# A change to a kernel

A Trainium2 kernel in Tile for eight cores. Each change is traced through the code before it is run; then its result is given, and at the end why.

## The kernel

This version passes the check below.

~~~python
import concourse.bass as bass
from concourse import mybir
from concourse.libnrt import (
    PhysicalAddress,
    get_dma_mask_from_physical,
    logical_to_physical_core_id,
)
BF = mybir.dt.bfloat16
F32 = mybir.dt.float32
U32 = mybir.dt.uint32
ACT = mybir.ActivationFunctionType
ALU = mybir.AluOpType
AX = mybir.AxisListType
ET = mybir.EngineType
MESH = ("core_a", "core_b", "hbm")
def input_shard_spec():
    return {"x": (MESH, None, None), "ctx_768": (MESH, None, None)}
def run(tasks):
    now, done, ready = 0.0, {}, {}
    live = list(tasks)
    while live:
        best = None
        for i, (name, gen, deps) in enumerate(live):
            if any(d not in done for d in deps):
                continue
            r = max([ready.get(name, 0.0)] + [done[d] for d in deps])
            key = (max(r, now), i)
            if best is None or key < best[0]:
                best = (key, i)
        (t, _), i = best
        name, gen, deps = live[i]
        try:
            pe, lat = next(gen)
            now = t + pe
            ready[name] = now + lat
        except StopIteration:
            done[name] = ready.get(name, now)
            live.pop(i)
def kernel(tc, ins, outs):
    nc = tc.nc
    x, ctx = ins["x"], ins["ctx_768"]
    out = outs[0]
    B, S, D, M, C, E, H = 4, 256, 256, 77, 192, 16, 128
    NT = 8
    RG = [list(range(8))]
    with (
        tc.sbuf_pool(name="const", bufs=1) as cp,
        tc.sbuf_pool(name="act", bufs=1) as ap_,
        tc.sbuf_pool(name="work", bufs=2) as wp,
    ):
        xs = ap_.tile([128, NT, D], BF, name="xs")
        ctxs = ap_.tile([M, B, C], BF, name="ctxs")
        recv = ap_.tile([128, 8, NT, D], BF, name="recv")
        ob = ap_.tile([128, NT, D], BF, name="ob")
        wq = cp.tile([128, 2, 512], BF, name="wq")
        wk = cp.tile([128, 2, 512], BF, name="wk")
        wv = cp.tile([128, 2, 512], BF, name="wv")
        wo = cp.tile([128, 4, D], BF, name="wo")
        bo = cp.tile([128, D], BF, name="bo")
        gx = cp.tile([128, 1], BF, name="gx")
        gf = cp.tile([128, 1], BF, name="gf")
        wg = cp.tile([E, D], BF, name="wg")
        w1 = cp.tile([128, E, 2, 256], BF, name="w1")
        w2 = cp.tile([128, E, D], BF, name="w2")
        ws1 = cp.tile([128, 2, 512], BF, name="ws1")
        ws2 = cp.tile([128, 2, D], BF, name="ws2")
        xv = x.rearrange("b (t p) d -> p (b t) d", p=128)
        def load_x(b):
            nc.sync.dma_start(out=xs[:, 2 * b : 2 * b + 2, :], in_=xv[:, 2 * b : 2 * b + 2, :])
        def load_kv(eng, w, n):
            eng.dma_start(out=w[:, 0, :], in_=ins[n][0:128, :])
            eng.dma_start(out=w[0:64, 1, :], in_=ins[n][128:192, :])
        warm = cp.tile([128, 1], F32, name="warm")
        nc.vector.memset(warm[:], 0.0)
        load_x(0)
        nc.scalar.dma_start(out=ctxs[:], in_=ctx.rearrange("b m c -> m b c"))
        nc.scalar.activation(warm[:], warm[:], ACT.Exp)
        load_kv(nc.sync, wk, "L0_xattn_Wk")
        nc.scalar.dma_start(out=wq[:], in_=ins["L0_xattn_Wq"].rearrange("(k p) n -> p k n", p=128))
        for b in range(1, B):
            load_x(b)
        load_kv(nc.sync, wv, "L0_xattn_Wv")
        nc.gpsimd.dma_start(out=gx[:], in_=ins["g_xattn"][None, :].to_broadcast([128, 1]))
        nc.gpsimd.dma_start(out=gf[:], in_=ins["g_ffn"][None, :].to_broadcast([128, 1]))
        nc.gpsimd.dma_start(out=bo[:], in_=ins["L0_xattn_bout"][None, :].to_broadcast([128, D]))
        nc.sync.dma_start(out=wg[:], in_=ins["L0_ffn_Wg"][:, :])
        nc.sync.dma_start(out=wo[:], in_=ins["L0_xattn_Wout"].rearrange("(k p) n -> p k n", p=128))
        nc.sync.dma_start(out=ws1[:], in_=ins["L0_ffn_Ws1"].rearrange("(k p) n -> p k n", p=128))
        nc.sync.dma_start(out=ws2[:], in_=ins["L0_ffn_Ws2"].rearrange("(k p) n -> p k n", p=128))
        for q in range(4):
            es = slice(4 * q, 4 * q + 4)
            nc.sync.dma_start(out=w1[:, es], in_=ins["L0_ffn_W1"][es].rearrange("e (k p) n -> p e k n", p=128))
            nc.sync.dma_start(out=w2[:, es], in_=ins["L0_ffn_W2"][es].rearrange("e p n -> p e n"))
        xnT = ap_.tile([128, 2, NT * 128], BF, name="xnT")
        xn2T = ap_.tile([128, 2, NT * 128], BF, name="xn2T")
        ctxT = ap_.tile([128, 2, B * M], BF, name="ctxT")
        kT = ap_.tile([128, 4, B * M], BF, name="kT")
        vs = ap_.tile([M, B, 8, 65], BF, name="vs")
        cwb = ap_.tile([128, B, E, 256], BF, name="cwb")
        lg = ap_.tile([128, NT, E], F32, name="lg")
        mx = ap_.tile([128, NT, 8], F32, name="mx")
        mi = ap_.tile([128, NT, 8], U32, name="mi")
        negms = [ap_.tile([128, 2, 128], BF, name=f"negm{b}") for b in range(B)]
        qT = ap_.tile([128, 4, NT * 128], BF, name="qT")
        wgT = ap_.tile([128, 2, E], F32, name="wgT")
        cwT = ap_.tile([E, NT * 128], BF, name="cwT")
        ident = cp.tile([128, 128], BF, name="ident")
        identf = cp.tile([128, 128], F32, name="identf")
        sel = cp.tile([128, 4, M], BF, name="sel")
        bt = cp.tile([128, D], F32, name="bt")
        xb = ap_.tile([128, NT, D], F32, name="xb")
        mhalf = cp.tile([128, 2], F32, name="mhalf")
        iota = cp.tile([128, E], F32, name="iota")
        tgx = cp.tile([128, 1], F32, name="tgx")
        tgf = cp.tile([128, 1], F32, name="tgf")
        nc.vector.memset(ident[:], 1.0)
        nc.vector.memset(mhalf[:], -0.5)
        nc.gpsimd.affine_select(
            out=ident[:], in_=ident[:], pattern=[[-1, 128]], compare_op=ALU.is_equal,
            fill=0.0, base=0, channel_multiplier=1,
        )
        nc.vector.memset(sel[:], 1.0)
        for t in negms:
            nc.vector.memset(t[:], 0.0)
        nc.vector.memset(vs[:, :, :, 64:65], 1.0)
        def late_consts():
            for r in (slice(0, 64), slice(64, 128)):
                nc.gpsimd.affine_select(
                    out=sel[r], in_=sel[r], pattern=[[-1, 4], [0, M]], compare_op=ALU.is_equal,
                    fill=0.0, base=0, channel_multiplier=1,
                )
            nc.gpsimd.tensor_copy(identf[:], ident[:])
            nc.gpsimd.iota(iota[:], pattern=[[1, E]], base=0, channel_multiplier=0,
                           allow_small_or_imprecise_dtypes=True)
        dram = nc.dram_tensor("cw_scratch", [B, E, 256], BF)
        with (
            tc.collective(replica_groups=RG, shared_outs=[recv[:]], sems=B) as cc,
            tc.psum_pool(name="ps", bufs=1) as pp,
        ):
            def bank(shape, dt, name):
                return pp.tile(shape, dt, tag="mm", bufs=6, name=name)
            def stats(src, t0, n, tag):
                st = wp.tile([128, n, 6], F32, tag="st" + tag, bufs=4)
                mv = wp.tile([128, n, 2], F32, tag="mv" + tag, bufs=4)
                rs = wp.tile([128, n], F32, tag="rs" + tag, bufs=4)
                for i in range(n):
                    nc.vector.bn_stats(st[:, i, :], src[:, t0 + i, :])
                for i in range(n):
                    nc.vector.bn_aggr(mv[:, i, :], st[:, i, :])
                nc.vector.tensor_scalar(rs[:], mv[:, :, 1], 1e-5, None, ALU.add)
                nc.gpsimd.tensor_tensor(rs[:], rs[:], mhalf[:, 0:n], ALU.pow)
                return mv, rs
            def norm1(b):
                mv, rs = stats(xs, 2 * b, 2, "a")
                yield
                xn = wp.tile([128, 2, D], BF, tag="xn", bufs=4)
                for i in range(2):
                    nc.vector.tensor_scalar(xn[:, i, :], xs[:, 2 * b + i, :], mv[:, i, 0:1], rs[:, i : i + 1], ALU.subtract, ALU.mult)
                yield xn
            def context():
                for b in range(B):
                    tp = bank([128, 2, 128], BF, "tpc")
                    nc.tensor.transpose(tp[:, 0, 0:M], ctxs[:, b, 0:128], ident[0:M, 0:M])
                    nc.tensor.transpose(tp[0:64, 1, 0:M], ctxs[:, b, 128:192], ident[0:M, 0:M])
                    nc.scalar.copy(ctxT[:, 0, b * M : (b + 1) * M], tp[:, 0, 0:M])
                    nc.scalar.copy(ctxT[0:64, 1, b * M : (b + 1) * M], tp[0:64, 1, 0:M])
                yield 0.6, 0.6
                for c in range(4):
                    ps = bank([128, 512], F32, "psk")
                    nc.tensor.matmul(ps[:, 0 : B * M], lhsT=wk[:, 0, c * 128 : (c + 1) * 128], rhs=ctxT[:, 0, :], start=True, stop=False)
                    nc.tensor.matmul(ps[:, 0 : B * M], lhsT=wk[0:64, 1, c * 128 : (c + 1) * 128], rhs=ctxT[0:64, 1, :], start=False, stop=True)
                    nc.scalar.activation(kT[:, c, :], ps[:, 0 : B * M], ACT.Copy, scale=0.125)
                    yield 0.4, 0.0
            def values(b):
                ps = bank([128, 512], F32, "psv")
                nc.tensor.matmul(ps[0:M, :], lhsT=ctxT[:, 0, b * M : (b + 1) * M], rhs=wv[:, 0, :], start=True, stop=False)
                nc.tensor.matmul(ps[0:M, :], lhsT=ctxT[0:64, 1, b * M : (b + 1) * M], rhs=wv[0:64, 1, :], start=False, stop=True)
                nc.scalar.copy(vs[:, b, :, 0:64], ps[0:M, :].rearrange("p (h d) -> p h d", d=64))
            def gate_weights():
                tpg = bank([128, 2, 128], BF, "tpg")
                for k in range(2):
                    nc.tensor.transpose(tpg[:, k, 0:E], wg[:, k * 128 : (k + 1) * 128], ident[0:E, 0:E])
                nc.scalar.copy(wgT[:], tpg[:, :, 0:E])
            state = {}
            def scores(b, xn):
                tok = slice(b * 256, (b + 1) * 256)
                cm = slice(b * M, (b + 1) * M)
                tp = bank([128, 2, 256], BF, "tpx")
                for i in range(2):
                    for k in range(2):
                        nc.tensor.transpose(tp[:, k, i * 128 : (i + 1) * 128], xn[:, i, k * 128 : (k + 1) * 128], ident[:])
                nc.scalar.copy(xnT[:, :, tok], tp[:])
                yield 0.3, 0.9
                for c2 in range(2):
                    ps = bank([128, 2, 256], F32, "psq")
                    for j in range(2):
                        c = 2 * c2 + j
                        for k in range(2):
                            nc.tensor.matmul(ps[:, j, :], lhsT=wq[:, k, c * 128 : (c + 1) * 128], rhs=xnT[:, k, tok], start=(k == 0), stop=(k == 1))
                    (nc.scalar.copy, nc.vector.tensor_copy)[c2](qT[:, 2 * c2 : 2 * c2 + 2, tok], ps[:])
                    yield 0.5, 0.9 * c2
                negm = negms[b]
                for i in range(2):
                    tt = slice(b * 256 + i * 128, b * 256 + (i + 1) * 128)
                    pss = [bank([128, 512], F32, f"psd{hp}") for hp in range(2)]
                    for c in range(4):
                        for hp in range(2):
                            r = slice(64 * hp, 64 * hp + 64)
                            nc.tensor.matmul(pss[hp][:, c * M : (c + 1) * M], lhsT=qT[r, c, tt], rhs=kT[r, c, cm], start=True, stop=True)
                    for hp in range(2):
                        nc.vector.tensor_reduce(
                            negm[:, i, 64 * hp : 64 * hp + 4],
                            pss[hp][:, 0 : 4 * M].rearrange("p (c m) -> p c m", m=M),
                            axis=AX.X, op=ALU.max, negate=True,
                        )
                    yield 0.25, 1.3 * i
                tpm = bank([128, 2, 128], BF, "tpm")
                for i in range(2):
                    nc.tensor.transpose(tpm[:, i, :], negm[:, i, :], ident[:])
                nmT = wp.tile([128, 256], BF, tag="nmT", bufs=4)
                nc.vector.tensor_copy(nmT[:], tpm[:].rearrange("p a b -> p (a b)"))
                yield 0.1, 0.6
                pT = wp.tile([M, 2, 4, 256], BF, tag="pT", bufs=4)
                for c2 in range(2):
                    sts = [bank([128, 2, 256], F32, f"sT{hp}") for hp in range(2)]
                    for j in range(2):
                        c = 2 * c2 + j
                        for hp in range(2):
                            r = slice(64 * hp, 64 * hp + 64)
                            nc.tensor.matmul(sts[hp][0:M, j, :], lhsT=kT[r, c, cm], rhs=qT[r, c, tok], start=True, stop=False)
                        for hp in range(2):
                            r = slice(64 * hp, 64 * hp + 64)
                            nc.tensor.matmul(sts[hp][0:M, j, :], lhsT=sel[r, c, :], rhs=nmT[r, :], start=False, stop=True)
                    for hp in range(2):
                        nc.scalar.activation(pT[:, hp, 2 * c2 : 2 * c2 + 2, :], sts[hp][0:M], ACT.Exp)
                    yield 0.55, 1.2 * c2
                state[b] = pT
            def attend(b):
                tok = slice(b * 256, (b + 1) * 256)
                pT = state[b]
                oT = wp.tile([128, 4, 256], BF, tag="oT", bufs=4)
                ons = []
                for i in range(2):
                    it = slice(i * 128, (i + 1) * 128)
                    on = wp.tile([128, 4, 2, 64], BF, tag="on", bufs=4)
                    for hp in range(2):
                        po = bank([128, 4, 65], F32, f"po{hp}")
                        for c in range(4):
                            nc.tensor.matmul(po[:, c, :], lhsT=pT[:, hp, c, it], rhs=vs[:, b, 2 * c + hp, :], start=True, stop=True)
                        rc = wp.tile([128, 4, 1], F32, tag="rc", bufs=4)
                        nc.vector.reciprocal(rc[:], po[:, :, 64:65])
                        nc.vector.tensor_tensor(on[:, :, hp, :], po[:, :, 0:64], rc[:].to_broadcast([128, 4, 64]), ALU.mult)
                    ons.append(on)
                    yield 0.27, 1.2 * i
                for i in range(2):
                    it = slice(i * 128, (i + 1) * 128)
                    tpo = bank([128, 4, 128], BF, "tpo")
                    for c in range(4):
                        nc.tensor.transpose(tpo[:, c, :], ons[i][:, c, :, :].rearrange("p a d -> p (a d)"), ident[:])
                    nc.scalar.copy(oT[:, :, it], tpo[:])
                yield 0.5, 1.0
                ys = bank([128, 2, 256], F32, "psy")
                for i in range(2):
                    it = slice(i * 128, (i + 1) * 128)
                    for c in range(4):
                        nc.tensor.matmul(ys[:, i, :], lhsT=oT[:, c, it], rhs=wo[:, c, :], start=(c == 0), stop=(c == 3))
                    nc.vector.scalar_tensor_tensor(
                        xb[:, 2 * b + i, :], ys[:, i, :], tgx[:], xb[:, 2 * b + i, :], ALU.mult, ALU.add)
                mv, rs = stats(xb, 2 * b, 2, "b")
                xn2 = wp.tile([128, 2, D], F32, tag="xn2", bufs=2)
                yield 1.0, 2.2
                for i in range(2):
                    nc.vector.tensor_scalar(xn2[:, i, :], xb[:, 2 * b + i, :], mv[:, i, 0:1], rs[:, i : i + 1], ALU.subtract, ALU.mult)
                yield 0.0, 0.8
                tp = bank([128, 2, 256], F32, "tpy")
                for i in range(2):
                    for k in range(2):
                        nc.tensor.transpose(tp[:, k, i * 128 : (i + 1) * 128], xn2[:, i, k * 128 : (k + 1) * 128], identf[:])
                xf = wp.tile([128, 2, 256], F32, tag="xf", bufs=2)
                nc.scalar.copy(xf[:], tp[:])
                nc.vector.tensor_copy(xn2T[:, :, tok], xf[:])
                yield 1.0, 0.8
                ps = bank([128, 2, E], F32, "psr")
                for i in range(2):
                    for k in range(2):
                        nc.tensor.matmul(ps[:, i, :], lhsT=xf[:, k, i * 128 : (i + 1) * 128], rhs=wgT[:, k, :], start=(k == 0), stop=(k == 1))
                t2 = slice(2 * b, 2 * b + 2)
                bc = [128, 2, E]
                nc.vector.tensor_copy(lg[:, t2, :], ps[:])
                for i in range(2 * b, 2 * b + 2):
                    nc.vector.max(mx[:, i, :], lg[:, i, :])
                    nc.vector.max_index(mi[:, i, :], mx[:, i, :], lg[:, i, :])
                mf = wp.tile([128, 2, 2], F32, tag="mf")
                ex = wp.tile(bc, F32, tag="ex")
                e1 = wp.tile(bc, F32, tag="e1")
                sm = wp.tile([128, 2, 1], F32, tag="sm")
                m0 = wp.tile(bc, F32, tag="m0")
                m1 = wp.tile(bc, F32, tag="m1")
                cw = wp.tile(bc, BF, tag="cw")
                nc.vector.tensor_tensor(ex[:], lg[:, t2, :], mx[:, t2, 0:1].to_broadcast(bc), ALU.subtract)
                nc.scalar.activation(ex[:], ex[:], ACT.Tanh, scale=0.5)
                nc.vector.tensor_copy(mf[:], mi[:, t2, 0:2])
                io = iota[:, None, :].to_broadcast(bc)
                nc.vector.tensor_tensor(m0[:], io, mf[:, :, 0:1].to_broadcast(bc), ALU.is_equal)
                nc.vector.tensor_tensor(m1[:], io, mf[:, :, 1:2].to_broadcast(bc), ALU.is_equal)
                nc.vector.tensor_tensor(m0[:], m0[:], m1[:], ALU.add)
                nc.vector.tensor_scalar(e1[:], ex[:], -1.0, 1.0, ALU.mult, ALU.add)
                nc.vector.reciprocal(e1[:], e1[:])
                nc.vector.scalar_tensor_tensor(ex[:], ex[:], 1.0, e1[:], ALU.add, ALU.mult)
                nc.vector.tensor_reduce(sm[:], ex[:], axis=AX.X, op=ALU.add)
                nc.vector.reciprocal(sm[:], sm[:])
                nc.vector.tensor_tensor(m0[:], m0[:], sm[:].to_broadcast(bc), ALU.mult)
                nc.vector.tensor_tensor(cw[:], ex[:], m0[:], ALU.mult)
                yield 0.1, 3.0
                tpw = bank([128, 2, 128], BF, "tpw")
                for i in range(2):
                    nc.tensor.transpose(tpw[0:E, i, :], cw[:, i, :], ident[:])
                nc.vector.tensor_copy(cwT[:, tok], tpw[0:E].rearrange("p a b -> p (a b)"))
                nc.sync.dma_start(out=dram[b], in_=cwT[:, tok])
                for q in range(2):
                    nc.sync.dma_start(
                        out=cwb[:, b, 8 * q : 8 * q + 8, :],
                        in_=dram[b, 8 * q : 8 * q + 8][None].to_broadcast([128, 8, 256]),
                    )
                yield 0.1, 0.0
            zs = {}
            def moe(b):
                tk = slice(b * 256, (b + 1) * 256)
                z = pp.tile([128, 2, D], F32, tag="z", bufs=2, name="z")
                zs[b] = z
                pend = None
                def down(last):
                    hh, wds = pend
                    for j in range(2):
                        for i in range(2):
                            nc.tensor.matmul(
                                z[:, i, :], lhsT=hh[:, j, i * 128 : (i + 1) * 128], rhs=wds[j],
                                start=(u == 1 and j == 0 and i == 0), stop=(last and j == 1), skip_group_check=True,
                            )
                for u in range(9):
                    es = [E, E + 1] if u == 0 else [2 * u - 2, 2 * u - 1]
                    pg = bank([128, 2, 256], F32, "g")
                    pu = bank([128, 2, 256], F32, "u")
                    wds = []
                    for ps, off in ((pg, 1), (pu, 0)):
                        for j, e in enumerate(es):
                            for k in range(2):
                                if e < E:
                                    w = w1[:, e, k, off * 128 : off * 128 + 128]
                                else:
                                    w = ws1[:, k, off * 256 + j * 128 : off * 256 + j * 128 + 128]
                                nc.tensor.matmul(ps[:, j, :], lhsT=w, rhs=xn2T[:, k, tk], start=(k == 0), stop=(k == 1))
                    wds = [w2[:, e, :] if e < E else ws2[:, j, :] for j, e in enumerate(es)]
                    sg = wp.tile([128, 2, 256], BF, tag="sg", bufs=4)
                    hh = wp.tile([128, 2, 256], BF, tag="hh", bufs=4)
                    nc.scalar.activation(sg[:], pg[:], ACT.Silu)
                    if u > 0:
                        sc = wp.tile([128, 2, 256], BF, tag="sc", bufs=4)
                        nc.vector.tensor_tensor(sc[:], sg[:], cwb[:, b, es[0] : es[0] + 2, :], ALU.mult)
                        nc.vector.tensor_tensor(hh[:], pu[:], sc[:], ALU.mult)
                        down(False)
                    else:
                        nc.vector.tensor_tensor(hh[:], pu[:], sg[:], ALU.mult)
                    pend = (hh, wds)
                    yield 1.6, (3.0 if u == 0 else 0.0)
                u = 9
                down(True)
                yield 0.5, 0.0
                finish(b)
                yield 0.0, 0.0
            ov = out.rearrange("(r b) (t p) d -> r p (b t) d", r=8, p=128)
            def finish(n):
                ts = slice(2 * n, 2 * n + 2)
                z = zs[n]
                for i in range(2):
                    nc.vector.scalar_tensor_tensor(
                        ob[:, 2 * n + i, :], z[:, i, :], tgf[:], xb[:, 2 * n + i, :], ALU.mult, ALU.add)
                for arm in tc.SwitchCoreId([ET.Pool, ET.SP], n=128):
                    me = arm.logical % 8
                    base = arm.logical - me
                    if me == 0:
                        if n == 0:
                            cc.wait_entry_barrier(synchronizes=[recv[:]])
                        total = 0
                        for r in range(1, 8):
                            src = logical_to_physical_core_id(base + r, arm.node_id_4, trn_type="TRN2")
                            total += bin(get_dma_mask_from_physical(src, arm.pa.phys)).count("1")
                        cc.wait_inc(cc.sems[n], total, acquire=[recv[:, :, ts, :]])
                        nc.sync.dma_start(out=ov[0, :, ts, :], in_=ob[:, ts, :])
                        for r in range(1, 8):
                            nc.sync.dma_start(out=ov[r, :, ts, :], in_=recv[:, r, ts, :])
                    else:
                        dst = logical_to_physical_core_id(base, arm.node_id_4, trn_type="TRN2")
                        pa = PhysicalAddress.from_phys(dst, node_id=arm.node_id_4)
                        cc.remote_dma(
                            recv[:, me, ts, :].rearrange("p t d -> p (t d)"),
                            ob[:, ts, :].rearrange("p t d -> p (t d)"),
                            remote_sem=cc.sems[n],
                            pid=pa.pnc, routing_id=pa.rid,
                            dma_engine_mask=get_dma_mask_from_physical(arm.pa.phys, dst),
                        )
            gens = [norm1(b) for b in range(B)]
            next(gens[0])
            late_consts()
            xns = [None] * B
            for b in range(1, B):
                next(gens[b])
                xns[b - 1] = next(gens[b - 1])
            xns[B - 1] = next(gens[B - 1])
            nc.scalar.activation(tgx[:], gx[:], ACT.Tanh)
            nc.scalar.activation(tgf[:], gf[:], ACT.Tanh)
            nc.gpsimd.tensor_scalar(bt[:], bo[:], tgx[:], None, ALU.mult)
            for t in range(NT):
                nc.gpsimd.tensor_tensor(xb[:, t, :], xs[:, t, :], bt[:], ALU.add)
            def simple(f, *a):
                f(*a)
                yield 0.5, 0.0
            tasks = [["ctx", context(), []]]
            for b in range(B):
                tasks.append([f"s{b}", scores(b, xns[b]), ["ctx"] if b == 0 else []])
            for b in range(B):
                tasks.append([f"v{b}", simple(values, b), ["ctx", f"s{b}"] if b == 0 else ["ctx"]])
            tasks.append(["g", simple(gate_weights), ["v3"]])
            for b in range(B):
                tasks.append([f"a{b}", attend(b), [f"s{b}", f"v{b}"]])
            for b in range(B):
                tasks.append([f"m{b}", moe(b), ["s3", f"a{b}"] + ([f"m{b-1}"] if b else [])])
            run(tasks)
~~~

## The check

Each version is built for the chip and then run in the instruction-level simulator with its race detector on. The run must end, and the outputs must be finite and agree with the reference within bounds. A version can fail by a data race, a semaphore race, a deadlock, NaN or inf, wrong values, a read of memory that it has not written, or a refusal by the build. The simulator fills memory that was never written with NaN and refuses most reads of bytes that still belong to an earlier tile. Tile gives a tile its slot at its first write; tiles of one tag take their slots in the order in which the code first writes them, while other ready work may be reordered; a deadlock over slots is found when the kernel is built. The race detector takes semaphore waits and drains, with what follows from them, as order. Queue order serves between TensorE's matmuls and transposes, except in the row-tile case below; on another engine it does not order a compute instruction's write after an earlier compute instruction's read, whatever the distance. It also counts as data races, when nothing orders them, two engines on one PSUM bank and 32-partition quadrant, reads included; two matmuls from different row tiles of one tiling mode into one bank and quadrant; and two Pool instructions in which different Q7 cores both read or both write the same 16 partitions, the cores being counted from each operand's start partition. A wait on an engine's compute instruction covers its earlier compute instructions. Most reads of SBUF or PSUM bytes last written under another tensor's name are refused, padding included.

## Change 1, to the kernel above

~~~diff
--- before.py
+++ after.py
@@ -15,27 +15,38 @@
 MESH = ("core_a", "core_b", "hbm")
 def input_shard_spec():
     return {"x": (MESH, None, None), "ctx_768": (MESH, None, None)}
-def run(tasks):
-    now, done, ready = 0.0, {}, {}
+SEM = 0.12
+def run(tasks, t0, banks):
+    free = {e: t0 for e in "PAVGD"}
+    ring = [t0] * banks
+    done, ready = {}, {}
     live = list(tasks)
     while live:
         best = None
-        for i, (name, gen, deps) in enumerate(live):
+        for i, (name, gen, deps, prio) in enumerate(live):
             if any(d not in done for d in deps):
                 continue
-            r = max([ready.get(name, 0.0)] + [done[d] for d in deps])
-            key = (max(r, now), i)
+            r = max([ready.get(name, 0.0), free["P"]] + [done[d] for d in deps])
+            key = r + prio
             if best is None or key < best[0]:
-                best = (key, i)
-        (t, _), i = best
-        name, gen, deps = live[i]
+                best = (key, i, r)
+        _, i, t = best
+        name, gen, deps, prio = live[i]
         try:
-            pe, lat = next(gen)
-            now = t + pe
-            ready[name] = now + lat
+            nb, chain = next(gen)
         except StopIteration:
-            done[name] = ready.get(name, now)
+            done[name] = t if name not in ready else ready[name]
             live.pop(i)
+            continue
+        for k in range(nb):
+            t = max(t, ring[k])
+        for eng, cost in chain:
+            t = max(t, free[eng]) + cost
+            free[eng] = t
+            t += SEM
+        ready[name] = t
+        if nb:
+            ring = sorted(ring[nb:] + [t] * nb)
 def kernel(tc, ins, outs):
     nc = tc.nc
     x, ctx = ins["x"], ins["ctx_768"]
@@ -80,9 +91,9 @@
         for b in range(1, B):
             load_x(b)
         load_kv(nc.sync, wv, "L0_xattn_Wv")
-        nc.gpsimd.dma_start(out=gx[:], in_=ins["g_xattn"][None, :].to_broadcast([128, 1]))
-        nc.gpsimd.dma_start(out=gf[:], in_=ins["g_ffn"][None, :].to_broadcast([128, 1]))
-        nc.gpsimd.dma_start(out=bo[:], in_=ins["L0_xattn_bout"][None, :].to_broadcast([128, D]))
+        nc.sync.dma_start(out=gx[:], in_=ins["g_xattn"][None, :].to_broadcast([128, 1]))
+        nc.sync.dma_start(out=gf[:], in_=ins["g_ffn"][None, :].to_broadcast([128, 1]))
+        nc.sync.dma_start(out=bo[:], in_=ins["L0_xattn_bout"][None, :].to_broadcast([128, D]))
         nc.sync.dma_start(out=wg[:], in_=ins["L0_ffn_Wg"][:, :])
         nc.sync.dma_start(out=wo[:], in_=ins["L0_xattn_Wout"].rearrange("(k p) n -> p k n", p=128))
         nc.sync.dma_start(out=ws1[:], in_=ins["L0_ffn_Ws1"].rearrange("(k p) n -> p k n", p=128))
@@ -164,13 +175,13 @@
                     nc.tensor.transpose(tp[0:64, 1, 0:M], ctxs[:, b, 128:192], ident[0:M, 0:M])
                     nc.scalar.copy(ctxT[:, 0, b * M : (b + 1) * M], tp[:, 0, 0:M])
                     nc.scalar.copy(ctxT[0:64, 1, b * M : (b + 1) * M], tp[0:64, 1, 0:M])
-                yield 0.6, 0.6
+                yield 4, [("P", 0.7), ("A", 1.0)]
                 for c in range(4):
                     ps = bank([128, 512], F32, "psk")
                     nc.tensor.matmul(ps[:, 0 : B * M], lhsT=wk[:, 0, c * 128 : (c + 1) * 128], rhs=ctxT[:, 0, :], start=True, stop=False)
                     nc.tensor.matmul(ps[:, 0 : B * M], lhsT=wk[0:64, 1, c * 128 : (c + 1) * 128], rhs=ctxT[0:64, 1, :], start=False, stop=True)
                     nc.scalar.activation(kT[:, c, :], ps[:, 0 : B * M], ACT.Copy, scale=0.125)
-                    yield 0.4, 0.0
+                    yield 1, [("P", 0.4), ("A", 0.31)]
             def values(b):
                 ps = bank([128, 512], F32, "psv")
                 nc.tensor.matmul(ps[0:M, :], lhsT=ctxT[:, 0, b * M : (b + 1) * M], rhs=wv[:, 0, :], start=True, stop=False)
@@ -182,15 +193,16 @@
                     nc.tensor.transpose(tpg[:, k, 0:E], wg[:, k * 128 : (k + 1) * 128], ident[0:E, 0:E])
                 nc.scalar.copy(wgT[:], tpg[:, :, 0:E])
             state = {}
-            def scores(b, xn):
+            def scores(b):
                 tok = slice(b * 256, (b + 1) * 256)
                 cm = slice(b * M, (b + 1) * M)
+                xn = xns[b]
                 tp = bank([128, 2, 256], BF, "tpx")
                 for i in range(2):
                     for k in range(2):
                         nc.tensor.transpose(tp[:, k, i * 128 : (i + 1) * 128], xn[:, i, k * 128 : (k + 1) * 128], ident[:])
                 nc.scalar.copy(xnT[:, :, tok], tp[:])
-                yield 0.3, 0.9
+                yield 1, [("P", 0.3), ("A", 0.48)]
                 for c2 in range(2):
                     ps = bank([128, 2, 256], F32, "psq")
                     for j in range(2):
@@ -198,7 +210,7 @@
                         for k in range(2):
                             nc.tensor.matmul(ps[:, j, :], lhsT=wq[:, k, c * 128 : (c + 1) * 128], rhs=xnT[:, k, tok], start=(k == 0), stop=(k == 1))
                     (nc.scalar.copy, nc.vector.tensor_copy)[c2](qT[:, 2 * c2 : 2 * c2 + 2, tok], ps[:])
-                    yield 0.5, 0.9 * c2
+                    yield 1, [("P", 0.6), ("AV"[c2], 0.55)]
                 negm = negms[b]
                 for i in range(2):
                     tt = slice(b * 256 + i * 128, b * 256 + (i + 1) * 128)
@@ -213,13 +225,13 @@
                             pss[hp][:, 0 : 4 * M].rearrange("p (c m) -> p c m", m=M),
                             axis=AX.X, op=ALU.max, negate=True,
                         )
-                    yield 0.25, 1.3 * i
+                    yield 2, [("P", 0.25), ("V", 0.78)]
                 tpm = bank([128, 2, 128], BF, "tpm")
                 for i in range(2):
                     nc.tensor.transpose(tpm[:, i, :], negm[:, i, :], ident[:])
                 nmT = wp.tile([128, 256], BF, tag="nmT", bufs=4)
                 nc.vector.tensor_copy(nmT[:], tpm[:].rearrange("p a b -> p (a b)"))
-                yield 0.1, 0.6
+                yield 1, [("P", 0.15), ("V", 0.2)]
                 pT = wp.tile([M, 2, 4, 256], BF, tag="pT", bufs=4)
                 for c2 in range(2):
                     sts = [bank([128, 2, 256], F32, f"sT{hp}") for hp in range(2)]
@@ -233,7 +245,7 @@
                             nc.tensor.matmul(sts[hp][0:M, j, :], lhsT=sel[r, c, :], rhs=nmT[r, :], start=False, stop=True)
                     for hp in range(2):
                         nc.scalar.activation(pT[:, hp, 2 * c2 : 2 * c2 + 2, :], sts[hp][0:M], ACT.Exp)
-                    yield 0.55, 1.2 * c2
+                    yield 2, [("P", 0.55), ("A", 0.96)]
                 state[b] = pT
             def attend(b):
                 tok = slice(b * 256, (b + 1) * 256)
@@ -251,14 +263,14 @@
                         nc.vector.reciprocal(rc[:], po[:, :, 64:65])
                         nc.vector.tensor_tensor(on[:, :, hp, :], po[:, :, 0:64], rc[:].to_broadcast([128, 4, 64]), ALU.mult)
                     ons.append(on)
-                    yield 0.27, 1.2 * i
+                    yield 2, [("P", 0.27), ("V", 0.86)]
                 for i in range(2):
                     it = slice(i * 128, (i + 1) * 128)
                     tpo = bank([128, 4, 128], BF, "tpo")
                     for c in range(4):
                         nc.tensor.transpose(tpo[:, c, :], ons[i][:, c, :, :].rearrange("p a d -> p (a d)"), ident[:])
                     nc.scalar.copy(oT[:, :, it], tpo[:])
-                yield 0.5, 1.0
+                yield 2, [("P", 0.55), ("A", 0.96)]
                 ys = bank([128, 2, 256], F32, "psy")
                 for i in range(2):
                     it = slice(i * 128, (i + 1) * 128)
@@ -268,10 +280,10 @@
                         xb[:, 2 * b + i, :], ys[:, i, :], tgx[:], xb[:, 2 * b + i, :], ALU.mult, ALU.add)
                 mv, rs = stats(xb, 2 * b, 2, "b")
                 xn2 = wp.tile([128, 2, D], F32, tag="xn2", bufs=2)
-                yield 1.0, 2.2
+                yield 1, [("P", 1.0), ("V", 1.8), ("G", 0.7)]
                 for i in range(2):
                     nc.vector.tensor_scalar(xn2[:, i, :], xb[:, 2 * b + i, :], mv[:, i, 0:1], rs[:, i : i + 1], ALU.subtract, ALU.mult)
-                yield 0.0, 0.8
+                yield 0, [("V", 0.65)]
                 tp = bank([128, 2, 256], F32, "tpy")
                 for i in range(2):
                     for k in range(2):
@@ -279,7 +291,7 @@
                 xf = wp.tile([128, 2, 256], F32, tag="xf", bufs=2)
                 nc.scalar.copy(xf[:], tp[:])
                 nc.vector.tensor_copy(xn2T[:, :, tok], xf[:])
-                yield 1.0, 0.8
+                yield 1, [("P", 1.0), ("A", 0.48), ("V", 0.34)]
                 ps = bank([128, 2, E], F32, "psr")
                 for i in range(2):
                     for k in range(2):
@@ -311,7 +323,7 @@
                 nc.vector.reciprocal(sm[:], sm[:])
                 nc.vector.tensor_tensor(m0[:], m0[:], sm[:].to_broadcast(bc), ALU.mult)
                 nc.vector.tensor_tensor(cw[:], ex[:], m0[:], ALU.mult)
-                yield 0.1, 3.0
+                yield 1, [("P", 0.3), ("V", 0.6), ("A", 0.15), ("V", 1.3)]
                 tpw = bank([128, 2, 128], BF, "tpw")
                 for i in range(2):
                     nc.tensor.transpose(tpw[0:E, i, :], cw[:, i, :], ident[:])
@@ -322,7 +334,7 @@
                         out=cwb[:, b, 8 * q : 8 * q + 8, :],
                         in_=dram[b, 8 * q : 8 * q + 8][None].to_broadcast([128, 8, 256]),
                     )
-                yield 0.1, 0.0
+                yield 1, [("P", 0.15), ("V", 0.2), ("D", 5.5)]
             zs = {}
             def moe(b):
                 tk = slice(b * 256, (b + 1) * 256)
@@ -341,7 +353,8 @@
                     es = [E, E + 1] if u == 0 else [2 * u - 2, 2 * u - 1]
                     pg = bank([128, 2, 256], F32, "g")
                     pu = bank([128, 2, 256], F32, "u")
-                    wds = []
+                    sg = wp.tile([128, 2, 256], BF, tag="sg", bufs=4)
+                    hh = wp.tile([128, 2, 256], BF, tag="hh", bufs=4)
                     for ps, off in ((pg, 1), (pu, 0)):
                         for j, e in enumerate(es):
                             for k in range(2):
@@ -350,24 +363,26 @@
                                 else:
                                     w = ws1[:, k, off * 256 + j * 128 : off * 256 + j * 128 + 128]
                                 nc.tensor.matmul(ps[:, j, :], lhsT=w, rhs=xn2T[:, k, tk], start=(k == 0), stop=(k == 1))
+                        if off == 1:
+                            nc.scalar.activation(sg[:], pg[:], ACT.Silu)
                     wds = [w2[:, e, :] if e < E else ws2[:, j, :] for j, e in enumerate(es)]
-                    sg = wp.tile([128, 2, 256], BF, tag="sg", bufs=4)
-                    hh = wp.tile([128, 2, 256], BF, tag="hh", bufs=4)
-                    nc.scalar.activation(sg[:], pg[:], ACT.Silu)
                     if u > 0:
                         sc = wp.tile([128, 2, 256], BF, tag="sc", bufs=4)
                         nc.vector.tensor_tensor(sc[:], sg[:], cwb[:, b, es[0] : es[0] + 2, :], ALU.mult)
                         nc.vector.tensor_tensor(hh[:], pu[:], sc[:], ALU.mult)
+                        yield 2, [("P", 1.05)]
                         down(False)
+                        yield 0, [("P", 0.52)]
                     else:
                         nc.vector.tensor_tensor(hh[:], pu[:], sg[:], ALU.mult)
+                        yield 2, [("P", 1.05)]
                     pend = (hh, wds)
-                    yield 1.6, (3.0 if u == 0 else 0.0)
                 u = 9
+                yield 0, [("V", 1.0)]
                 down(True)
-                yield 0.5, 0.0
+                yield 0, [("P", 0.5)]
                 finish(b)
-                yield 0.0, 0.0
+                yield 0, [("V", 0.8)]
             ov = out.rearrange("(r b) (t p) d -> r p (b t) d", r=8, p=128)
             def finish(n):
                 ts = slice(2 * n, 2 * n + 2)
@@ -399,30 +414,37 @@
                             pid=pa.pnc, routing_id=pa.rid,
                             dma_engine_mask=get_dma_mask_from_physical(arm.pa.phys, dst),
                         )
-            gens = [norm1(b) for b in range(B)]
-            next(gens[0])
-            late_consts()
+            def norms(b):
+                g = norm1(b)
+                next(g)
+                yield 0, [("V", 0.9), ("G", 0.7)]
+                xns[b] = next(g)
+                yield 0, [("V", 0.52)]
             xns = [None] * B
-            for b in range(1, B):
-                next(gens[b])
-                xns[b - 1] = next(gens[b - 1])
-            xns[B - 1] = next(gens[B - 1])
-            nc.scalar.activation(tgx[:], gx[:], ACT.Tanh)
-            nc.scalar.activation(tgf[:], gf[:], ACT.Tanh)
-            nc.gpsimd.tensor_scalar(bt[:], bo[:], tgx[:], None, ALU.mult)
-            for t in range(NT):
-                nc.gpsimd.tensor_tensor(xb[:, t, :], xs[:, t, :], bt[:], ALU.add)
+            for _ in norms(0):
+                pass
+            def gates():
+                nc.scalar.activation(tgx[:], gx[:], ACT.Tanh)
+                nc.scalar.activation(tgf[:], gf[:], ACT.Tanh)
+                nc.gpsimd.tensor_scalar(bt[:], bo[:], tgx[:], None, ALU.mult)
+                for t in range(NT):
+                    nc.gpsimd.tensor_tensor(xb[:, t, :], xs[:, t, :], bt[:], ALU.add)
+                yield 0, [("A", 0.2), ("G", 6.0)]
             def simple(f, *a):
                 f(*a)
-                yield 0.5, 0.0
-            tasks = [["ctx", context(), []]]
+                yield 1, [("P", 0.5), ("A", 0.48)]
+            tasks = [["ctx", context(), [], 0.0], ["n0", iter(()), [], 0.0]]
+            for b in range(1, B):
+                tasks.append([f"n{b}", norms(b), [f"n{b-1}"], 0.0])
+            tasks.append(["gates", gates(), ["ctx", "n3"], 0.0])
             for b in range(B):
-                tasks.append([f"s{b}", scores(b, xns[b]), ["ctx"] if b == 0 else []])
+                tasks.append([f"s{b}", scores(b), [f"n{b}"] + (["ctx"] if b == 0 else []), 0.3 * b])
             for b in range(B):
-                tasks.append([f"v{b}", simple(values, b), ["ctx", f"s{b}"] if b == 0 else ["ctx"]])
-            tasks.append(["g", simple(gate_weights), ["v3"]])
+                tasks.append([f"v{b}", simple(values, b), ["ctx"], 0.5 + 0.3 * b])
+            tasks.append(["g", simple(gate_weights), ["v3"], 2.0])
             for b in range(B):
-                tasks.append([f"a{b}", attend(b), [f"s{b}", f"v{b}"]])
+                tasks.append([f"a{b}", attend(b), [f"s{b}", f"v{b}", "gates"] + (["g"] if b == 0 else []), 0.3 * b])
             for b in range(B):
-                tasks.append([f"m{b}", moe(b), ["s3", f"a{b}"] + ([f"m{b-1}"] if b else [])])
-            run(tasks)
+                tasks.append([f"m{b}", moe(b), ["s3", f"a{b}"] + ([f"m{b-1}"] if b else []), 1.5])
+            late_consts()
+            run(tasks, 13.0, 6)
~~~

### Trace

1. Hunks in diff order.
- `run`: a cost model with five engine clocks `PAVGD`, a six-entry `ring` and a `prio`. It alone decides the order in which generators emit instructions.
- `gx`, `gf`, `bo` loads: `nc.gpsimd` becomes `nc.sync`.
- `context`, `scores`, `attend`: new yield values `(banks, chain)`; `scores` reads `xns[b]` at its first step.
- `moe`: Silu is issued between the gate and up matmuls; yields surround `down`; tags `sg`, `hh`, `mm`, `z`.
- Tail: norms 1 to 3 and `gates` become tasks; `late_consts()` moves after norms(0); new dependency lists.

2. DMA loads. `gx`, `gf`, `bo` are BF tiles. A cast would need the Pool queue (the Trainium skill's DMA page), but the source dtype is not printed; `xs` and all weights but `wq` already load on sync into BF. A zero-step source is allowed, with 128 partitions as the outer dim. No fault shown.

3. `moe`. At u=0, `hh` is written and `pend` becomes (hh0, wds0). At u=1, `down(False)` consumes hh0 with `start=(u == 1 and j == 0 and i == 0)`; then `pend` becomes hh1. After the loop `u = 9` precedes `down(True)`, which uses hh8. That makes 9 groups, as before. `pg` and `pu` are both consumed before the first yield, so no `mm` bank stays held. Six `mm` plus two `z` banks make 8. m{b} waits for m{b-1}. This closes.

4. Python in `run`: every task has four fields; the largest `nb` is 4, below 6; `n0` is `iter(())` and finishes at once. `xns` is assigned before `norms(0)` is advanced, and `s{b}` depends on `n{b}`. This closes.

5. Emission order matters: a consumer emitted before its producer has no earlier write to depend on. Two reads lack an explicit dependency: `kT` in s1 to s3 (only s0 has `ctx`), and `wgT` in a1 to a3 (only a0 has `["g"]`). Run by hand, t0=13:
- ctx step 1: P 13.7, ready 14.94. n1 step 1 ready 15.54. ctx c=0: P 15.34, ready 15.89. n1 ends, done 16.18, after ctx c=1 (P 16.29, ready 16.84).
- n2 starts; s1 has key 16.59 < ctx 16.84, so s1 `tpx` is emitted before `kT` is complete. Then ctx c=2 (P 17.24), s1 psq0 at key 17.62 (P 17.92), ctx c=3 at 17.92.
- s1's second `psq` comes later still (key 19.01), and its first `kT` read after that.
All four `kT` chunks are emitted first; `kT` closes on this timing.

6. Does `g` precede the first `wgT` read? The only writer is `nc.scalar.copy(wgT[:], tpg[:, :, 0:E])`, in task `g`, with dependency v3 and prio 2.0. The reader is `rhs=wgT[:, k, :]` in attend's seventh step. Continuing:
- n3 done at 21.57; `gates` runs there, G until 27.92, done 28.04.
- v0 runs at key 20.11. s1's last score step runs at 27.38, its end is 29.24. v1 runs at 29.63, emitted with P 29.33 and done 31.23.
- v2 runs at 31.49. v1's stop is taken at key 32.23, so a1 becomes eligible with P 31.43, key 31.73. v3 has prio 1.4 and has not run; a1 does not need it.

7. From there, P after each choice:

| chosen | key | P after | ready |
|---|---|---|---|
| a1 po0 | 31.73 | 31.70 | 33.31 |
| s3 psq0, s2 psd1 | 32.61, 33.05 | 32.70 | 33.10, 34.09 |
| a1 po1 | 33.61 | 33.58 | 34.95 |
| s3 psq1, s2 tpm | 34.48, 34.78 | 34.33 | 35.50, 35.70 |
| a1 tpo | 35.25 | 35.50 | 36.70 |
| s2 sT0 | 36.30 | 36.25 | 37.66 |
| a1 ys | 37.00 | 37.70 | 40.56 |
| s2 sT1, s3 psd0 | 38.30, 39.15 | 38.50 | 39.45, 40.52 |
| v3 | 39.90 | 39.00 | 39.93 |
| a2 po0 | 40.05 | 39.72 | 41.38 |
| a1 xn2 | 40.86 | 39.72 | 42.03 |

v3's stop is chosen at 41.33. Only now is `g` eligible, with key max(39.93, P)+2.

8. Race between `g` and a1:
- s3 psd1 at 41.42 (g 41.93): P 40.77, g becomes 42.77.
- a2 po1 at 41.98: P 41.65, g 43.65.
- a1 tpy at 42.33: P 43.03, a1 ready 44.21, g 45.03.
- s3 tpm at 43.93: P 43.18, g 45.18.
- a2 tpo at 44.27: P 44.22, g 46.22.
- a1: max(44.21, 44.22)+0.3 = 44.52. s3 is 45.31, a2 is 46.02.
a1's `psr` step is chosen with `g` still unrun. Its matmuls read `wgT` before anything has written it. The margin is 1.7 against `g` on that choice, and `g` recedes as P advances.

9. Could another write cover `wgT`? It is allocated as `wgT = ap_.tile([128, 2, E], F32, name="wgT")`, with no memset or DMA. With `bufs=1` in its own tag, no earlier instance fills it. Scheduler reordering cannot help: in emission order the Act copy is a write after a1's read, so it is placed behind it. All input values are irrelevant; the order is computed in Python.

10. Remaining places. `gates` precedes every attend, so `tgx` and `xb` have writers. `identf`, `sel`, `iota` come from `late_consts()` before `run`. In slot pressure, `xn2` and `xf` (bufs=2) and `on` (bufs=4) are shared by attends; up to step 8 only a1 and a2 are open, using four `on` slots. The semaphore totals in `finish` are unchanged, and m0 to m3 stay serial.

11. Weighing: the `wgT` read is certain on every schedule, since the emitted order is fixed at build time and a0 alone names `g`. The DMA and `moe` hunks close. The first failure forecast is a read of an unwritten tile at a1's router matmul; if it were let through, the NaN fill would follow from the same read.

Verdict before the run: it reads memory that it has not written, or goes out of bounds (chance of passing: 6 in 100).

### Result

The version read memory that it had not written, or went out of bounds.

~~~text
concourse.bass_interp.WorkerFailure: Worker process crashed during simulation: 1 (exit code 1), 2 (exit code 1), 3 (exit code 1), 4 (exit code 1), 5 (exit code 1), 6 (exit code 1), 7 (exit code 1), 8 (exit code 1)
Worker 1 raised RuntimeError: Attempt to read data for sbuf tensor wgT_161 (id: 37) accessed memory that's uninitialized
(The other workers' errors are in this exception's `raised`, and on stderr.)
~~~

## Trying a fix

Step 8 found this fault: the read of `wgT_161` (id 37) on Worker 1 is a1's router matmul, emitted before task `g` writes `wgT`. Every attend must name `g`, which must run early. The same slip, `kT` without `ctx` in s1 to s3, is mended too.

~~~diff
--- before.py
+++ after.py
@@ -439,10 +439,10 @@
             tasks.append(["gates", gates(), ["ctx", "n3"], 0.0])
             for b in range(B):
-                tasks.append([f"s{b}", scores(b), [f"n{b}"] + (["ctx"] if b == 0 else []), 0.3 * b])
+                tasks.append([f"s{b}", scores(b), [f"n{b}", "ctx"], 0.3 * b])
             for b in range(B):
                 tasks.append([f"v{b}", simple(values, b), ["ctx"], 0.5 + 0.3 * b])
-            tasks.append(["g", simple(gate_weights), ["v3"], 2.0])
+            tasks.append(["g", simple(gate_weights), ["v0"], 0.5])
             for b in range(B):
-                tasks.append([f"a{b}", attend(b), [f"s{b}", f"v{b}", "gates"] + (["g"] if b == 0 else []), 0.3 * b])
+                tasks.append([f"a{b}", attend(b), [f"s{b}", f"v{b}", "gates", "g"], 0.3 * b])
             for b in range(B):
                 tasks.append([f"m{b}", moe(b), ["s3", f"a{b}"] + ([f"m{b-1}"] if b else []), 1.5])
~~~

Both reads now have their writers emitted first whatever the model's costs. The risk is the new emission order: were all attends to wait for a late `g`, they could start together and fill the four `on` slots and six `mm` banks with blocked work. With `g` after `v0`, the attends should stay staggered by their scores. A fault behind the first one also remains possible, since the simulation stopped early. Chance of passing: 80 in 100.

The patched version passed the check.

The run confirms that `wgT` is written first; the patched version was not run on a chip. The patch cures the fault. That the reader is a1's comes from step 8. "which must run early" is too strong: `g` must only precede the first router matmul. The `ctx` hunk, untested alone, gives up emitting s1's transposes before `kT` is complete. The move of `g` from `v3` to `v0` is not needed for the write to come first: the name `g` in every attend's list does that. Calling `gate_weights()` before `run` would also put the write first; that was not run.

## Why change 1 failed

Tile derives dependencies from the order in which instructions are traced, so a matmul traced before the copy has no write to wait for, and the copy becomes a write after the read. The earlier kernel was protected only by the order that its own `run` chose. A chip would be harmed too: the matmul reads SBUF bytes not yet holding the gate weights, giving wrong routing.

The trace in hindsight. The forecast was right. Steps 6 to 8 decided it and hold when recomputed from the printed costs. The result settles that some `attend` read `wgT` first, not that it was a1 nor the 1.7 margin; the message names no instruction. The patched version also orders `kT` after `ctx`, so its pass does not test step 5's closing of `kT` on timing alone.

To carry over. When a change replaces the task picker that fixes emission order, list each tile written by one task and read by another, and check that every reader, not only batch 0, depends on the writer, directly or through other tasks, or that the write is traced before the picker starts.
